# A change to a kernel

A Trainium2 kernel in raw Bass. Each change is traced through the code before it is run; then its result is given, and at the end why.

## The inputs

From the reference program:

~~~python
kernel_name = 'mk_xattn_seq_d2_seqx_r8_12c2cf'
~~~

The reference program's inputs, by name, type and shape:

~~~text
x: float32 [8, 256, 256]
ctx_2048: float32 [8, 64, 256]
mask_BxS2_ik0: int32 [8, 64]
L0_xattn_ln1_scale: float32 [256]
L0_xattn_ln1_offset: float32 [256]
L0_xattn_wq1: float32 [256, 2048]
L0_xattn_bq1: float32 [2048]
L0_xattn_wk1: float32 [256, 2048]
L0_xattn_bk1: float32 [2048]
L0_xattn_wv1: float32 [256, 2048]
L0_xattn_bv1: float32 [2048]
L0_xattn_wo1: float32 [2048, 256]
L0_xattn_bo1: float32 [256]
L0_xattn_bias_k1: float32 [1, 1, 16, 128]
L0_xattn_bias_v1: float32 [1, 1, 16, 128]
L0_xattn_ln2_scale: float32 [256]
L0_xattn_ln2_offset: float32 [256]
L0_xattn_wq2: float32 [256, 2048]
L0_xattn_bq2: float32 [2048]
L0_xattn_wk2: float32 [256, 2048]
L0_xattn_bk2: float32 [2048]
L0_xattn_wv2: float32 [256, 2048]
L0_xattn_bv2: float32 [2048]
L0_xattn_wo2: float32 [2048, 256]
L0_xattn_bo2: float32 [256]
L0_xattn_bias_k2: float32 [1, 1, 16, 128]
L0_xattn_bias_v2: float32 [1, 1, 16, 128]
L0_xattn_ln_mlp_scale: float32 [256]
L0_xattn_ln_mlp_offset: float32 [256]
L0_xattn_w_fc1: float32 [256, 1024]
L0_xattn_b_fc1: float32 [1024]
L0_xattn_w_fc2: float32 [1024, 256]
L0_xattn_b_fc2: float32 [256]
L1_xattn_q_w: float32 [256, 256]
L1_xattn_q_b: float32 [256]
L1_xattn_kv_w: float32 [256, 512]
L1_xattn_kv_b: float32 [512]
L1_xattn_out_w: float32 [256, 256]
L1_xattn_out_b: float32 [256]
L1_xattn_postnorm_w: float32 [256]
L1_xattn_mlp_w1: float32 [256, 1024]
L1_xattn_mlp_b1: float32 [1024]
L1_xattn_mlp_w2: float32 [1024, 256]
L1_xattn_mlp_b2: float32 [256]
~~~

## The kernel

This version passes the check below. Parts that the changes do not touch are left out, as marked.

~~~python
from contextlib import ExitStack
import concourse.bass as bass
from concourse import mybir
F32 = mybir.dt.float32
BF16 = mybir.dt.bfloat16
I32 = mybir.dt.int32
ALU = mybir.AluOpType
ACT = mybir.ActivationFunctionType
AX = mybir.AxisListType
P = 128
B, Q, T, D = 8, 256, 64, 256
H, K = 16, 128
DC = D // P
QT = Q // P
NU = B * QT
# ... lines 16 to 20 left out
F = 4 * D
FC = F // P
H1, DH = 16, 16
N1 = Q + T
LAYERS = 2
# ... lines 26 to 31 stand in the diff
ROWS_1 = ROW_MASK + 1
ROWS_2 = ROW_MASK + 2
def build_program(nc, a, out):
    with ExitStack() as ctx:
        def sb(name, shape, dt=F32, c=ctx):
            return c.enter_context(nc.sbuf_tensor(name, shape, dt))
        sems = {}
        def sem(name):
            if name not in sems:
                sems[name] = ctx.enter_context(nc.semaphore(name))
            return sems[name]
        ps = ctx.enter_context(nc.psum_tensor("ps", [P, 8, 512], F32))
        bank = [ps[:, i, :] for i in range(8)]
        x_sb = sb("x_sb", [P, NU, D])
        ctxT = sb("ctxT", [P, DC, BT])
        ident = sb("ident", [P, P])
        mhalf = sb("mhalf", [P, 1])
        eps = sb("eps", [P, 2])
        tick = sb("tick", [P, 1])
        stats = sb("stats", [P, 2, 6])
# ... lines 52 to 63 stand in the diff
        bvc = sb("bvc", [P, LAYERS, H], c=regA)
        biaskc = sb("biaskc", [P, LAYERS, H], c=regA)
        biasvc = sb("biasvc", [P, LAYERS, H], c=regA)
        rows16 = sb("rows16", [H, LAYERS, 3, K], c=regA)
        prod16 = sb("prod16", [H, K], c=regA)
# ... lines 69 to 88 left out
        regB = ExitStack()
        y_sb = sb("y_sb", [P, NU, D], c=regB)
        hM = sb("hM", [P, 2, DC, 512], c=regB)
        gT = sb("gT", [P, 2, FC, 512], c=regB)
# ... lines 93 to 96 left out
        ow = sb("ow", [P, DC, D], c=regB)
        qbc = sb("qbc", [P, DC], c=regB)
        kbc = sb("kbc", [P, DC], c=regB)
        vbb = sb("vbb", [P, D], c=regB)
        obb = sb("obb", [P, D], c=regB)
        mask_i = sb("mask_i", [B, T], I32, c=regB)
        mask_f = sb("mask_f", [B, T], c=regB)
        mask_g = sb("mask_g", [B, T], c=regB)
        mask_row = sb("mask_row", [B, N1], BF16, c=regB)
        latT = sb("latT", [P, DC, Q], c=regB)
        ctxd = sb("ctxd", [P, DC, 2, T], c=regB)
        proj = sb("proj", [P, 2, DC, N1], c=regB)
        part = sb("part", [P, 2, DC, 3, N1], BF16, c=regB)
        Qst = sb("Qst", [ROWS_2, 2, H1, Q], BF16, c=regB)
        Kst = sb("Kst", [ROWS_2, 2, H1, N1], BF16, c=regB)
        vlat = sb("vlat", [P, 2, 2, H1, 2, DH], c=regB)
        vctx = sb("vctx", [P, 2, H1, 2, DH], c=regB)
        mx1 = sb("mx1", [P, 2, QT, H1], c=regB)
        nmx = sb("nmx", [H1, 2, Q], BF16, c=regB)
        plat = gT[:].rearrange("p s (a i) n -> p s a i n", i=4)[:, 0]
        pctx = sb("pctx", [P, 2, 2, Q], c=regB)
        pv_raw = sb("pv_raw", [P, 4, Q], c=regB)
# ... lines 119 to 130 stand in the diff
            return wstage[:, i, 256 + m * P:256 + (m + 1) * P]
        def wv_h(i, c):
            return wstage[:, i, 512 + c * K:512 + (c + 1) * K]
        def wo_h(i, lo=0, hi=D):
            return wstage[:, i, 768 + lo:768 + hi]
        uprod = p_sb[:, 0:DC * K].rearrange("p (c k) -> p c k", c=DC)
        c_sb = pn[0:H, 0:B * T1]
        WK5 = WK[:].rearrange("p m b (h t) -> p m b h t", t=T1)
        mlpw = [(w[:, 0:DC * F].rearrange("p (c f) -> p c f", c=DC), w[:, DC * F:].rearrange("p (c d) -> p c d", c=FC))
# ... lines 140 to 142 left out
        def unit(layer, k, qt):
            return NU * layer + QT * k + qt + 1
# ... lines 145 to 149 left out
        def wait(eng, s, value):
            if isinstance(value, int) and value <= 0:
# ... lines 152 to 154 left out
        def _(sp):
            sp.dma_start(ctxT[:], a["ctxT"].rearrange("(c p) n -> p c n", p=P)).then_inc(sem("ctx_in"), 16)
            def small_loads():
# ... lines 158 to 162 left out
                ):
                    sp.dma_start(dst, src).then_inc(sem("small_in"), 16)
# ... lines 165 to 196 left out
            for layer in range(LAYERS):
# ... lines 198 to 201 left out
                if layer == 0:
                    sp.dma_start(x_sb[:], x_dram).then_inc(sem("x_in"), 16)
                wait(sp, "av_mm", NU * layer)
# ... lines 205 to 211 left out
            for n in range(2):
                if n == 1:
                    sp.wait_ge(sem("av_mm"), NU * LAYERS)
                    sp.wait_ge(sem("logit_mm"), NU * LAYERS)
                    sp.wait_ge(sem("resid_done"), NU * LAYERS)
                w1, w2 = mlpw[n]
                sp.dma_start(w1, a[f"w1_{n}"].rearrange("(c p) f -> p c f", p=P)).then_inc(sem(f"mlpw_in{n}"), 16)
                sp.dma_start(w2, a[f"w2_{n}"].rearrange("(c p) d -> p c d", p=P)).then_inc(sem(f"mlpw_in{n}"), 16)
# ... lines 220 to 227 left out
            for dst, src in loads:
                sp.dma_start(dst, src).then_inc(sem("l1w_in"), 16)
# ... lines 230 to 241 left out
            def stack_in(k, s):
# ... lines 243 to 257 left out
                sp.dma_start(Kst[ROW_MASK:ROW_MASK + 1, s, :, :],
                             mrows[bass.ds(b, 1), :].unsqueeze(1).broadcast_to([1, H1, N1])).then_inc(sem(f"stack_in{s}"), 16)
# ... lines 260 to 280 left out
            for n in range(4):
                sp.wait_ge(sem("fc2_done"), 16 + 4 * (n + 1))
                sp.dma_start(out_dram[:, 4 * n:4 * n + 4, :], x_sb[:, 4 * n:4 * n + 4, :]).then_inc(sem("out_done"), 16)
            sp.wait_ge(sem("out_done"), 64)
        @block.gpsimd
        def _(pool):
            nc.gpsimd.memset(ident[:], 0.0).then_inc(sem("ident_zero"), 1)
# ... lines 288 to 295 left out
            def root(n, s, e):
                pool.wait_ge(sem("var_done"), n)
# ... lines 298 to 300 left out
                nc.gpsimd.tensor_tensor(rstd[:, s, :], vareps[:, s, :], mhalf[:], ALU.pow).then_inc(sem("rstd_done"), 1)
# ... lines 302 to 305 left out
            pool.wait_ge(sem("av_mm"), NU * LAYERS)
            pool.wait_ge(sem("logit_mm"), NU * LAYERS)
            pool.wait_ge(sem("resid_done"), NU * LAYERS)
# ... lines 309 to 326 left out
        def _(pe):
            def mm(o, w, r, start=True, stop=True):
                return pe.matmul(o, w, r, start=start, stop=stop)
# ... lines 330 to 385 left out
            def turn_h(layer, k, qt):
                n = unit(layer, k, qt)
                pe.wait_ge(sem("z_done"), n)
# ... lines 389 to 391 left out
                ins.then_inc(sem("h_mm"), 1)
# ... lines 393 to 415 left out
            def turn_p(layer, b, qt):
                n = unit(layer, b, qt)
                pe.wait_ge(sem("pn_done"), n)
                wait(pe, "resid_done", n - 1)
                pe.transpose(bank[7][0:H, D:D + P], pn[:, NPAIR * P:], ident[:])
                for j in range(NPAIR):
                    ins = pe.transpose(bank[4 + j // 4][:, (j % 4) * P:(j % 4 + 1) * P], pn[:, j * P:(j + 1) * P], ident[:])
                    if j % 4 == 3:
                        ins.then_inc(sem("p_mm"), 1)
            def pv(layer, b, qt):
                n = unit(layer, b, qt)
                for j in range(NPAIR):
                    if j % 4 == 0:
# ... lines 429 to 438 stand in the diff
                    pe.wait_ge(sem("resid_done"), NU * layer)
                    pe.wait_ge(sem("c_done"), layer)
                    pe.wait_ge(sem("vwb_done"), layer)
                for e in range(2):
# ... lines 443 to 456 left out
                for s in range(2):
                    for qt in range(QT):
                        att_unit(layer, 0, s, qt, first=(s == 0 and qt == 0))
                with pe.Fori(1, B // 2 - 1) as k2:
                    for s in range(2):
                        for qt in range(QT):
                            att_unit(layer, k2, s, qt)
                for s in range(2):
                    for qt in range(QT):
                        att_unit(layer, B // 2 - 1, s, qt, last=(s == 1 and qt == 1))
                if layer < LAYERS - 1:
                    pe.wait_ge(sem("sub_done"), NU * (layer + 1))
                    pe.wait_ge(sem("c_done"), layer + 1)
# ... lines 470 to 476 stand in the diff
                    wait(pe, "hM_done", 2 * (4 * n + t))
# ... lines 478 to 484 stand in the diff
                    for f in range(FC):
# ... lines 486 to 493 stand in the diff
                        wait(pe, "fc2_done", r - 1)
# ... lines 495 to 518 stand in the diff
                b = k * 2 + s
                pe.wait_ge(sem("xlat_done"), b + 1)
                if not known_int(b, 3):
                    pe.wait_ge(sem("attn_done"), b - 2)
                elif b:
                    pe.wait_ge(sem("vc_done"), b)
                for u in range(2):
                    for m in range(DC):
                        ins = pe.transpose(bank[1][:, m * Q + u * P:m * Q + (u + 1) * P], z_sb[:, u, m * P:(m + 1) * P], ident[:])
                ins.then_inc(sem("lat_t_mm"), 1)
            def q_product(k, s, between=nothing):
                b = k * 2 + s
                pe.wait_ge(sem("latT_done"), b + 1)
                for m in range(DC):
                    for c in range(DC):
                        ins = mm(bank[1][:, m * Q:(m + 1) * Q], qw[:, c, m * P:(m + 1) * P], latT[:, c, :], c == 0, c == DC - 1)
                        if (m, c) == (DC - 1, DC - 1):
                            ins.then_inc(sem("q_mm"), 1)
                        between()
# ... lines 538 to 544 stand in the diff
                    if m:
                        pe.wait_ge(sem("q_read"), b + 1)
                    for c in range(DC):
                        mm(bank[m][:, 0:Q], kw[:, c, m * P:(m + 1) * P], latT[:, c, :], c == 0, c == DC - 1)
                        between()
                    for c in range(DC):
                        ins = mm(bank[m][:, Q:N1], kw[:, c, m * P:(m + 1) * P], ctxT[:, c, bass.ds(b * T, T)], c == 0, c == DC - 1)
                    ins.then_inc(sem("kk_mm"), 1)
            def v_latents(k, s):
                b = k * 2 + s
                pe.wait_ge(sem("k_read"), 2 * b + 1)
                wait(pe, "nmx_done", b)
                for u in range(2):
                    for c in range(DC):
                        ins = mm(bank[0][:, u * D:(u + 1) * D], latT[:, c, u * P:(u + 1) * P], vw[:, c, :], c == 0, c == DC - 1)
                ins.then_inc(sem("vl_mm"), 1)
            def v_context(k, s):
                b = k * 2 + s
                pe.wait_ge(sem("k_read"), 2 * b + 2)
                pe.wait_ge(sem("ctxd_done"), b + 1)
                for c in range(DC):
                    ins = mm(bank[1][:, 0:D], ctxd[:, c, :, :].rearrange("p r t -> p (r t)"), vw[:, c, :], c == 0, c == DC - 1)
                ins.then_inc(sem("v_mm"), 1)
            def max_rounds(k, s, first, end):
                b = k * 2 + s
                for r in range(first, end):
# ... lines 571 to 573 left out
                    wait(pe, "mx_done", b * 32 + r - 1)
                    mm(bank[4 + r % 2][:, 0:N1], Qst[0:ROWS_1, s, h, qt * P:(qt + 1) * P], Kst[0:ROWS_1, s, h, :]
                       ).then_inc(sem("max_mm"), 1)
# ... lines 577 to 586 stand in the diff
            def second_context(k, s, g):
                b = k * 2 + s
                if g == 0:
                    pe.wait_ge(sem(f"nmx_in{s}"), k * 16 + 16)
                wait(pe, "pctx_done", b * 4 + g)
                for i in range(4):
                    h = 4 * g + i
                    ins = mm(bank[6][64 * (i % 2):64 * (i % 2) + 64, (i // 2) * Q:(i // 2 + 1) * Q],
                             Kst[0:ROWS_2, s, h, Q:N1], Qst[0:ROWS_2, s, h, :])
                ins.then_inc(sem("ctxp_mm"), 1)
            def second_latents(k, s, g, e):
                b = k * 2 + s
                wait(pe, "plat_done", b * 8 + 2 * g + e)
                for i in range(2):
                    h = 4 * g + 2 * e + i
                    for c in range(2):
                        ins = mm(bank[2 + i][:, c * Q:(c + 1) * Q], Kst[0:ROWS_2, s, h, c * P:(c + 1) * P], Qst[0:ROWS_2, s, h, :])
                ins.then_inc(sem("lat_mm"), 1)
            def values_product(k, s, g, between=nothing):
# ... lines 606 to 609 left out
                wait(pe, "raw_done", b * 4 + g)
                o = [bank[7][32 * i:32 * i + 32, 0:Q] for i in range(4)]
                for c in range(2):
                    for i in range(4):
                        h = 4 * g + i
                        mm(o[i], vlat[:, s, c, h, :, :].rearrange("p r d -> p (r d)"), plat[:, g % 2, i, c * Q:(c + 1) * Q], c == 0, False)
                    between()
                for i in range(4):
                    h = 4 * g + i
                    rows = slice(64 * (i % 2), 64 * (i % 2) + 64)
                    ins = mm(o[i], vctx[rows, s, h, :, :].rearrange("p r d -> p (r d)"), pctx[rows, g % 2, i // 2, :], False, True)
                ins.then_inc(sem("o_mm"), 1)
                between()
            def turn_pv(b):
                pe.wait_ge(sem("raw_done"), b * 4 + 4)
                near_end = isinstance(b, int)
# ... lines 626 to 628 left out
                wait(pe, "y_read", b)
                for u in range(2):
                    for g in range(4):
                        ins = pe.transpose(bank[u][:, g * P:(g + 1) * P], pv_raw[:, g, u * P:(u + 1) * P], ident[:])
                ins.then_inc(sem("pv_turned"), 1)
            def turn_attn(b):
                pe.wait_ge(sem("attn_done"), b + 1)
                for c in range(DC):
# ... lines 637 to 650 stand in the diff
                before = k * 2 + s - 1
                taken = [0]
                def maxima(rounds=1):
                    if ahead:
                        end = min(taken[0] + rounds, 32)
                        max_rounds(*one, taken[0], end)
                        taken[0] = end
                if ahead:
                    v_latents(*one)
                    v_context(*one)
                second_context(k, s, 0)
                second_latents(k, s, 0, 0)
                if behind:
                    turn_pv(before)
                second_latents(k, s, 0, 1)
                second_context(k, s, 1)
                if ahead > 1:
# ... lines 668 to 698 stand in the diff
                    turn_max(*one)
                values_product(k, s, 3)
            pe.wait_ge(sem("gelu_done"), FC * 4)
# ... lines 702 to 704 left out
            for s in range(2):
                latents(0, s)
                q_product(0, s)
# ... lines 708 to 713 left out
            for s in range(2):
                l1_step(0, s, behind=(s == 1))
            with pe.Fori(1, B // 2 - 1) as k:
                for s in range(2):
# ... lines 718 to 731 stand in the diff
                n = NPAIR * layer + j
                g = 2 * n + i
                act.wait_ge(sem("k_mm"), g + 1)
                if not (isinstance(g, int) and g < 2):
                    act.wait_ge(sem("kfold_mm"), g - 1)
                nc.scalar.activation(kT[:, i, :], bank[0], ACT.Identity, bias=bkc[:, layer, bass.ds(j * 2 + i, 1)]
# ... lines 738 to 740 left out
                nc.scalar.activation(vT[:, i, :], bank[1], ACT.Identity, bias=bvc[:, layer, bass.ds(j * 2 + i, 1)]
                                     ).then_inc(sem("vT_done"), 1)
            def kv_pair(layer, j, first=False):
# ... lines 744 to 747 left out
                for q in range(4):
                    act.wait_ge(sem("vfold_mm"), 4 * n + q + 1)
                    nc.scalar.activation(VW[:, 2 * q:2 * q + 2, bass.ds(j, 1), :].rearrange("p b o d -> p b (o d)"),
                                         bank[(5, 6, 7, 5)[q]].rearrange("p (b d) -> p b d", b=2), ACT.Copy
                                         ).then_inc(sem("vw_done"), 1)
            def turned_h(layer, k, qt):
                n = unit(layer, k, qt)
                act.wait_ge(sem("h_mm"), n)
                if not (isinstance(n, int) and n <= 2):
                    act.wait_ge(sem("logit_mm"), n - 2)
                for m in range(DC):
                    ins = nc.scalar.activation(hT[:, qt, m, :], bank[6][:, m * P:(m + 1) * P], ACT.Identity,
                                               bias=lnsc[:, layer, 1, m:m + 1], scale=lnsc[:, layer, 0, m:m + 1])
# ... lines 761 to 771 left out
            def att_unit(layer, b, qt, first=False, last=False):
# ... lines 773 to 778 left out
                nc.scalar.activation(p_sb[:], p_sb[:], ACT.Exp, scale=float(K) ** -0.5
                                     ).then_inc(sem("exp_done"), 1)
            act.wait_ge(sem("small_in"), 16 * 9)
            act.wait_ge(sem("pool_const"), 1)
            for layer in range(LAYERS):
# ... lines 784 to 789 left out
                nc.scalar.activation(VWb[0:H, :], bank[4][0:H, 0:D], ACT.Copy).then_inc(sem("vwb_done"), 1)
                turned_h(layer, 0, 0)
                for qt in range(QT):
                    att_unit(layer, 0, qt, first=(qt == 0))
                with act.Fori(1, B - 1) as b:
                    for qt in range(QT):
                        att_unit(layer, b, qt)
                for qt in range(QT):
                    att_unit(layer, B - 1, qt, last=(qt == 1))
# ... lines 799 to 805 stand in the diff
                    if t >= 2:
                        act.wait_ge(sem("fc1_mm"), FC * (4 * n + t - 1))
                    for m in range(DC):
                        nc.scalar.activation(hM[:, t % 2, m, :], bank[6 + m], ACT.Identity,
                                             bias=lnsc[:, LAYERS + n, 1, m:m + 1], scale=lnsc[:, LAYERS + n, 0, m:m + 1]
                                             ).then_inc(sem("hM_done"), 1)
                turned(0)
                for t in range(4):
                    for f in range(FC):
# ... lines 815 to 831 stand in the diff
                nc.scalar.activation(latT[:], bank[1].rearrange("p (c q) -> p c q", c=DC), ACT.Copy
                                     ).then_inc(sem("latT_done"), 1)
            def biased(b, e):
# ... lines 835 to 840 left out
                for m in range(DC):
                    if e == 0:
                        src, bias, width = bank[1][:, m * Q:(m + 1) * Q], qbc[:, m:m + 1], Q
                    else:
                        act.wait_ge(sem("kk_mm"), b * 2 + m + 1)
                        src, bias, width = bank[m][:, 0:N1], kbc[:, m:m + 1], N1
                    nc.scalar.activation(proj[:, e, m, 0:width], src, ACT.Identity, bias=bias)
                    ins = nc.scalar.activation(part[:, e, m, 0, 0:width], src, ACT.Identity, bias=bias)
                    if e == 1:
                        ins.then_inc(sem("k_read"), 1)
# ... lines 851 to 857 left out
            def turned_attn(b):
                act.wait_ge(sem("attn_turned"), b + 1)
                nc.scalar.activation(aT[:], bank[0].rearrange("p (c q) -> p c q", c=DC), ACT.Copy
                                     ).then_inc(sem("aT_done"), 1)
# ... lines 862 to 867 left out
            def exp_latents(b, g, e):
                act.wait_ge(sem("lat_mm"), b * 8 + 2 * g + e + 1)
                nc.scalar.activation(plat[:, g % 2, 2 * e:2 * e + 2, :], ps[:, 2:4, :], ACT.Exp,
                                     scale=1.0 / DH).then_inc(sem("plat_done"), 1)
            def raw(b, g):
# ... lines 873 to 875 left out
                nc.scalar.activation(pv_raw[:, g, :], bank[7][:, 0:Q], ACT.Copy).then_inc(sem("raw_done"), 1)
            def l1_step(b, ahead=2, behind=True, latents_left=True):
                exp_context(b, 0)
                exp_latents(b, 0, 0)
                exp_latents(b, 0, 1)
                if ahead > 1:
                    turned_latents(b + 2)
                if behind:
                    turned_attn(b - 1)
                exp_context(b, 1)
                if ahead > 1:
                    biased(b + 2, 0)
                exp_latents(b, 1, 0)
                raw(b, 0)
                if ahead > 1:
                    second_part(b + 2, 0)
# ... lines 892 to 899 stand in the diff
                exp_latents(b, 2, 1)
                if latents_left:
                    latents(b + 3)
                exp_context(b, 3)
                exp_latents(b, 3, 0)
                exp_latents(b, 3, 1)
# ... lines 906 to 917 left out
            for b in range(2):
                l1_step(b, behind=(b == 1))
            with act.Fori(2, B - 3) as b:
# ... lines 921 to 928 stand in the diff
            def row_stats(n, s, row):
                if not (isinstance(n, int) and n <= 2):
                    dve.wait_ge(sem("z_done"), n - 2)
                V.bn_stats(stats[:, s, :], row).then_inc(sem("stats_done"), 1)
                dve.wait_ge(sem("stats_done"), n)
                V.memset(tick[:], 0.0)
                V.bn_aggr(meanvar[:, s, :], stats[:, s, :]).then_inc(sem("var_done"), 1)
            def row_norm(n, s, row):
                dve.wait_ge(sem("rstd_done"), n)
                if not (isinstance(n, int) and n <= 2):
                    dve.wait_ge(sem("h_mm"), n - 2)
                V.tensor_scalar(z_sb[:, s, :], row, meanvar[:, s, 0:1], rstd[:, s, :], ALU.subtract, ALU.mult
                                ).then_inc(sem("z_done"), 1)
            def x_row(b, qt):
                return x_sb[:, bass.ds(b * QT + qt, 1), :].rearrange("p o d -> p (o d)")
# ... lines 944 to 965 left out
            def key_constants(layer):
# ... lines 967 to 970 left out
                for e in range(2):
# ... lines 972 to 975 left out
                    V.tensor_reduce(cconst[:, layer, e:e + 1], prod16[:], AX.X, ALU.add).then_inc(sem("prod16_done"), 1)
# ... lines 977 to 979 left out
                V.tensor_scalar(c3[:, :, 0:T], bank[0][0:H, :].rearrange("h (b t) -> h b t", t=T),
                                cconst[:, layer, 0:1], None, ALU.add).then_inc(sem("c_done"), 1)
                V.tensor_copy(c3[:, :, T], cconst[:, layer, 1:2].broadcast_to([H, B])).then_inc(sem("cp"), 1)
                dve.wait_ge(sem("c_done"), layer + 1)
                for j in range(3):
# ... lines 985 to 987 left out
                    if j < 2:
                        ins.then_inc(sem("cp"), 1)
                        dve.wait_ge(sem("cp"), n + 2)
                        V.tensor_tensor(c_sb, c_sb, c_parts[:, j, :], ALU.subtract).then_inc(sem("cp"), 1)
# ... lines 992 to 994 left out
            def residual(layer, b, qt):
                n = unit(layer, b, qt)
                dve.wait_ge(sem("av_mm"), n)
                V.tensor_tensor(x_row(b, qt), bank[7][:, 0:D], x_row(b, qt), ALU.add).then_inc(sem("resid_done"), 1)
            def att_unit(layer, b, qt, first=False, last=False):
                n = unit(layer, b, qt)
                if not last:
                    row_stats(n + 2, qt, x_row(b + 1, qt))
# ... lines 1003 to 1007 left out
                V.tensor_tensor(p_sb[:].rearrange("p (g h t) -> p g h t", g=NG, t=T1), s4,
                                mx[:, qt, :].rearrange("p (g h) -> p g h", g=NG).unsqueeze(3).broadcast_to([P, NG, H // NG, T1]),
                                ALU.subtract).then_inc(sem("sub_done"), 1)
                if not last:
                    row_norm(n + 2, qt, x_row(b + 1, qt))
                dve.wait_ge(sem("exp_done"), n)
                p3 = p_sb[:].rearrange("p (h t) -> p h t", t=T1)
                V.tensor_reduce(sm[:], p3, AX.X, ALU.add).then_inc(sem("sum_done"), 1)
# ... lines 1016 to 1018 left out
                wait(dve, "p_mm", 2 * n - 2)
                V.tensor_tensor(pn[:, NPAIR * P:], p3[:, :, T], rs[:], ALU.mult)
                V.tensor_tensor(pn[:, 0:NPAIR * P].rearrange("p (h t) -> p h t", t=T), p3[:, :, 0:T],
# ... lines 1022 to 1027 stand in the diff
                wait(dve, "logit_mm", NU * layer)
                wait(dve, "p_mm", 2 * NU * layer)
                for e in range(2):
                    kv_pair(layer, 0, e)
# ... lines 1032 to 1038 left out
                wait(dve, "resid_done", NU * layer)
                for qt in range(QT):
                    row_stats(unit(layer, 0, qt), qt, x_row(0, qt))
                    row_norm(unit(layer, 0, qt), qt, x_row(0, qt))
                for qt in range(QT):
                    att_unit(layer, 0, qt, first=(qt == 0))
                with dve.Fori(1, B - 1) as b:
                    for qt in range(QT):
# ... lines 1047 to 1077 stand in the diff
                        r = 4 * (4 * n + t) + i
# ... lines 1079 to 1095 stand in the diff
            dve.wait_ge(sem("row_zero"), 1)
            V.tensor_copy(mask_f[:], mask_i[:]).then_inc(sem("mask_step"), 1)
            dve.wait_ge(sem("mask_step"), 1)
            V.tensor_scalar(mask_g[:], mask_f[:], 0.0, MASKED, ALU.is_equal, ALU.mult).then_inc(sem("mask_step"), 1)
# ... lines 1100 to 1102 left out
            def split(k, s, e, step):
                b = k * 2 + s
                rest = proj[:, e, :, 0:(Q, N1)[e]]
                parts = part[:, e, :, :, 0:(Q, N1)[e]]
                if step == 0:
                    dve.wait_ge(sem(("q_read", "k_read")[e]), (b + 1, 2 * b + 2)[e])
                    V.tensor_tensor(rest, rest, parts[:, :, 0, :], ALU.subtract).then_inc(sem(("q_rest", "k_rest")[e]), 1)
                else:
                    dve.wait_ge(sem(("q_second", "k_second")[e]), b + 1)
                    V.tensor_tensor(parts[:, :, 2, :], rest, parts[:, :, 1, :], ALU.subtract
                                    ).then_inc(sem(("qpart_done", "kpart_done")[e]), 1)
# ... lines 1114 to 1130 left out
            def max_rounds(k, s, first, end):
                b = k * 2 + s
                for r in range(first, end):
                    qt, h = r // H1, r % H1
                    dve.wait_ge(sem("max_mm"), b * 32 + r + 1)
                    V.tensor_reduce(mx1[:, s, qt, h:h + 1], bank[4 + r % 2][:, 0:N1], AX.X, ALU.max
                                    ).then_inc(sem("mx_done"), 1)
            def negated_maxima(k, s):
                b = k * 2 + s
                dve.wait_ge(sem("mxt_mm"), b + 1)
                V.tensor_scalar(nmx[:, s, :], bank[0][0:H1, 0:Q], -1.0, None, ALU.mult).then_inc(sem("nmx_done"), 1)
            def normalised(b):
# ... lines 1143 to 1146 left out
                V.tensor_tensor(attn[:].rearrange("p u (h d) -> p u h d", d=DH), heads[:, :, :, 0:DH],
                                rsum[:].unsqueeze(3).broadcast_to([P, QT, H1, DH]), ALU.mult).then_inc(sem("attn_done"), 1)
            def output(b):
                row = [y_sb[:, bass.ds(b * QT + u, 1), :].rearrange("p o d -> p (o d)") for u in range(2)]
                for u in range(2):
                    ins = V.tensor_tensor(row[u], x_row(b, u), obb[:], ALU.add)
                ins.then_inc(sem("ybias_done"), 1)
                dve.wait_ge(sem("ybias_done"), b + 1)
                dve.wait_ge(sem("y_mm"), b + 1)
                for u in range(2):
                    ins = V.tensor_tensor(row[u], bank[0][:, u * D:(u + 1) * D], row[u], ALU.add)
                ins.then_inc(sem("y_read"), 1)
            def l1_step(k, s, ahead=2, behind=True):
                one = (k + s, 1 - s)
                two = (k + 1, s)
                before = k * 2 + s - 1
                def maxima(first, end):
                    if ahead:
                        max_rounds(*one, first, end)
                if ahead:
                    v_latents(*one)
# ... lines 1168 to 1189 stand in the diff
                for e in range(2):
                    for step in range(2):
                        split(0, s, e, step)
                if s == 0:
# ... lines 1194 to 1197 left out
            for s in range(2):
                l1_step(0, s, behind=(s == 1))
            with dve.Fori(1, B // 2 - 1) as k:
                for s in range(2):
# ... lines 1202 to 1211 stand in the diff
    from concourse.bass_utils import run_bass_kernel_spmd
    v = {k: np.asarray(x) for k, x in inputs.items()}
    def cols(n, width=P):
        return v[n].reshape(-1, width).T
    arrays = {"x": v["x"], "ctxT": v["ctx_2048"].reshape(BT, D).T, "mask": v["mask_BxS2_ik0"]}
    l0 = "L0_xattn_"
    for n in range(LAYERS):
        wq, wk, wv, wo = (v[f"{l0}w{c}{n + 1}"] for c in "qkvo")
        by_head = lambda w: w.reshape(DC, P, H, K).transpose(2, 1, 0, 3).reshape(H, P, DC * K)
        arrays[f"whead{n}"] = np.concatenate(
            [by_head(wk), wq.reshape(D, H, K).transpose(1, 2, 0), by_head(wv), wo.reshape(H, K, D)], axis=2)
        arrays[f"bq{n}"] = v[f"{l0}bq{n + 1}"].reshape(H, K)
# ... lines 1224 to 1227 left out
    arrays["rows16"] = np.stack([np.stack([v[f"{l0}{c}{n + 1}"].reshape(H, K) for c in ("bq", "bk", "bias_k")], 1)
                                 for n in range(LAYERS)], 1)
    arrays["bo"] = np.stack([v[f"{l0}bo{n + 1}"] for n in range(LAYERS)])
    norms = [(v[f"{l0}ln{n}_scale"], v[f"{l0}ln{n}_offset"]) for n in ("1", "2", "_mlp")]
    norms.append((v["L1_xattn_postnorm_w"], np.zeros(D, np.float32)))
# ... lines 1233 to 1252 left out
~~~

## The check

Each version is built for the chip and then run in the instruction-level simulator with its race detector on. The run must end, and the outputs must be finite and agree with the reference within bounds. A version can fail by a data race, a semaphore race, a deadlock, NaN or inf, wrong values, a read of memory that it has not written, or a refusal by the build. The simulator fills memory that was never written with NaN and refuses most reads of bytes that still belong to an earlier tile.

## Change 1, to the kernel above

~~~diff
--- before.py
+++ after.py
@@ -26,6 +26,7 @@
 NPAIR = H // 2
 LN_EPS = 1e-5
 RMS_EPS = 1e-6
+TURN_AFTER = 5
 MASKED = -1e30
 PRODUCTS = [(0, 0), (0, 1), (1, 0), (1, 1), (0, 2), (2, 0)]
 ROW_MASK = len(PRODUCTS) * DH
@@ -52,12 +53,11 @@
         meanvar = sb("meanvar", [P, 2, 2])
         vareps = sb("vareps", [P, 2, 1])
         rstd = sb("rstd", [P, 2, 1])
-        z_sb = sb("z_sb", [P, 2, D])
+        z_sb = sb("z_sb", [P, 4, D])
         lnsc = sb("lnsc", [P, 4, 2, DC])
         b1c = sb("b1c", [P, 2, FC])
         b2bc = sb("b2bc", [P, 2, D])
         stage = sb("stage", [P, 2 * FC * D])
-        stage2 = sb("stage2", [P, 4, K])
         block = ctx.enter_context(nc.Block())
         regA = ExitStack()
         bkc = sb("bkc", [P, LAYERS, H], c=regA)
@@ -119,12 +119,13 @@
         rsum = sb("rsum", [P, QT, H1], c=regB)
         attn = sb("attn", [P, QT, D], c=regB)
         aT = sb("aT", [P, DC, Q], c=regB)
-        squares = sb("squares", [P, D], c=regB)
+        squares = sb("squares", [P, 2, D], c=regB)
         regB.close()
         qparts = nc.dram_tensor("qparts", (2, DC * P, 3, Q), BF16, kind="Internal").ap()
         kparts = nc.dram_tensor("kparts", (2, DC * P, 3, N1), BF16, kind="Internal").ap()
         mrows = nc.dram_tensor("mrows", (B, N1), BF16, kind="Internal").ap()
         wstage = stage[:].rearrange("p (s n) -> p s n", s=4)
+        stage2 = z_sb[:, 2:4, :].rearrange("p u (i k) -> p (u i) k", k=K)
         def wk_h(i, c):
             return wstage[:, i, c * K:(c + 1) * K]
         def wqT_h(i, m):
@@ -429,10 +430,10 @@
                         pe.wait_ge(sem("pT_done"), 2 * (n - 1) + j // 4 + 1)
                     mm(bank[7][:, 0:D], pT[:, j, :], VW[:, bass.ds(b, 1), j, :].rearrange("p o d -> p (o d)"), j == 0, False)
                 mm(bank[7][:, 0:D], pTb[0:H + 1, :], VWb[:], False, True).then_inc(sem("av_mm"), 1)
-            pe.wait_ge(sem("small_in"), 16 * 9)
             for layer in range(LAYERS):
                 if not layer:
                     kv_products(0, 0, 0, 0)
+                    pe.wait_ge(sem("small_in"), 16 * 9)
                 else:
                     pe.wait_ge(sem("pT_done"), 2 * NU * layer)
                     pe.wait_ge(sem("hT_done"), NU * layer)
@@ -470,7 +471,9 @@
                     kv_products(layer + 1, 0, 0, 0)
                 turn_p(layer, B - 1, 1)
                 pv(layer, B - 1, 1)
-            def mlp(n):
+            def nothing():
+                pass
+            def mlp(n, between=nothing):
                 w1, w2 = mlpw[n]
                 u0 = NU * (LAYERS + n)
                 def turn(t):
@@ -478,7 +481,7 @@
                     for i in range(4):
                         pe.wait_ge(sem("z_done"), u0 + 4 * t + i + 1)
                         for m in range(DC):
-                            ins = pe.transpose(bank[6 + m][:, i * P:(i + 1) * P], z_sb[:, i % 2, m * P:(m + 1) * P], ident[:])
+                            ins = pe.transpose(bank[6 + m][:, i * P:(i + 1) * P], z_sb[:, i, m * P:(m + 1) * P], ident[:])
                         ins.then_inc(sem("h_mm"), 1)
                 def fc1(t):
                     pe.wait_ge(sem("hM_done"), 2 * (4 * n + t + 1))
@@ -486,8 +489,10 @@
                         g = FC * (4 * n + t) + f
                         wait(pe, "gelu_done", g - 3)
                         for m in range(DC):
-                            ins = mm(bank[f % 4], w1[:, m, f * P:(f + 1) * P], hM[:, t % 2, m, :], m == 0, m == DC - 1)
+                            ins = mm(bank[2 + f % 4], w1[:, m, f * P:(f + 1) * P], hM[:, t % 2, m, :], m == 0, m == DC - 1)
                         ins.then_inc(sem("fc1_mm"), 1)
+                        if t < 3 and f == TURN_AFTER:
+                            turn(t + 1)
                 def fc2(t):
                     for i in range(4):
                         r = 4 * (4 * n + t) + i
@@ -495,24 +500,21 @@
                         for f in range(FC):
                             if i == 0:
                                 pe.wait_ge(sem("gelu_done"), FC * (4 * n + t) + f + 1)
-                            ins = mm(bank[4 + i % 2][:, 0:D], gT[:, t % 2, f, i * P:(i + 1) * P], w2[:, f, :], f == 0, f == FC - 1)
+                            ins = mm(bank[i % 2][:, 0:D], gT[:, t % 2, f, i * P:(i + 1) * P], w2[:, f, :], f == 0, f == FC - 1)
                         ins.then_inc(sem("fc2_mm"), 1)
                 pe.wait_ge(sem(f"mlpw_in{n}"), 32)
                 turn(0)
-                for t in range(4):
+                fc1(0)
+                between()
+                for t in range(1, 4):
                     fc1(t)
-                    if t < 3:
-                        turn(t + 1)
-                    if t:
-                        fc2(t - 1)
+                    fc2(t - 1)
                 fc2(3)
             pe.wait_ge(sem("sub_done"), NU * LAYERS)
             pe.wait_ge(sem("pT_done"), 2 * NU * LAYERS)
             pe.wait_ge(sem("hT_done"), NU * LAYERS)
             pe.wait_ge(sem("resid_done"), NU * LAYERS)
             mlp(0)
-            def nothing():
-                pass
             def known_int(b, limit):
                 return isinstance(b, int) and b < limit
             def latents(k, s):
@@ -538,7 +540,7 @@
             def k_product(k, s, between=nothing):
                 b = k * 2 + s
                 if not known_int(b, 3):
-                    pe.wait_ge(sem("y_read"), b - 2)
+                    pe.wait_ge(sem("aT_done"), b - 2)
                 elif b:
                     pe.wait_ge(sem("vl_done"), b)
                 for m in range(DC):
@@ -577,10 +579,10 @@
             def turn_max(k, s):
                 b = k * 2 + s
                 pe.wait_ge(sem("mx_done"), b * 32 + 32)
-                if isinstance(b, int) and b == B - 1:
+                if known_int(b, 2):
+                    pe.wait_ge(sem("k_read"), 2 * b + 3)
+                else:
                     pe.wait_ge(sem("y_read"), b - 1)
-                else:
-                    pe.wait_ge(sem("k_read"), 2 * b + 3)
                 for qt in range(QT):
                     ins = pe.transpose(bank[0][0:H1, qt * P:(qt + 1) * P], mx1[:, s, qt, :], ident[:])
                 ins.then_inc(sem("mxt_mm"), 1)
@@ -637,14 +639,15 @@
                     for u in range(2):
                         ins = pe.transpose(bank[0][:, c * Q + u * P:c * Q + (u + 1) * P], attn[:, u, c * P:(c + 1) * P], ident[:])
                 ins.then_inc(sem("attn_turned"), 1)
-            def out_product(b, between=nothing):
+            def out_product(b, u, between=nothing):
                 pe.wait_ge(sem("aT_done"), b + 1)
-                for u in range(2):
-                    for c in range(DC):
-                        ins = mm(bank[0][:, u * D:(u + 1) * D], aT[:, c, u * P:(u + 1) * P], ow[:, c, :], c == 0, c == DC - 1)
-                        if (u, c) == (1, DC - 1):
-                            ins.then_inc(sem("y_mm"), 1)
-                        between()
+                if not (isinstance(b, int) and b + 3 >= B):
+                    pe.wait_ge(sem("k_read"), 2 * b + 7)
+                for c in range(DC):
+                    ins = mm(bank[0][:, u * D:(u + 1) * D], aT[:, c, u * P:(u + 1) * P], ow[:, c, :], c == 0, c == DC - 1)
+                    if (u, c) == (1, DC - 1):
+                        ins.then_inc(sem("y_mm"), 1)
+                    between()
             def l1_step(k, s, ahead=2, behind=True):
                 one = (k + s, 1 - s)
                 two = (k + 1, s)
@@ -668,31 +671,33 @@
                     latents(*two)
                 if behind:
                     turn_attn(before)
+                if ahead > 1:
+                    q_product(*two)
                 maxima(2)
-                if ahead > 1:
-                    q_product(*two, maxima)
                 second_latents(k, s, 1, 0)
                 maxima()
-                if behind:
-                    out_product(before, maxima)
                 values_product(k, s, 0, maxima)
                 second_latents(k, s, 1, 1)
                 maxima()
                 if ahead > 1:
                     k_product(*two, maxima)
+                second_latents(k, s, 2, 0)
+                maxima(2)
                 second_context(k, s, 2)
-                maxima()
-                second_latents(k, s, 2, 0)
                 maxima()
                 values_product(k, s, 1, maxima)
                 second_latents(k, s, 2, 1)
-                maxima()
+                maxima(2)
                 second_context(k, s, 3)
                 maxima()
+                if behind:
+                    out_product(before, 0, maxima)
                 second_latents(k, s, 3, 0)
                 maxima(2)
+                if behind:
+                    out_product(before, 1, maxima)
                 second_latents(k, s, 3, 1)
-                maxima()
+                maxima(2)
                 values_product(k, s, 2, maxima)
                 maxima(32)
                 if ahead:
@@ -718,14 +723,16 @@
                     l1_step(k, s)
             for s in range(2):
                 l1_step(B // 2 - 1, s, ahead=1 - s)
+            def last_output():
+                turn_attn(B - 1)
+                for u in range(2):
+                    out_product(B - 1, u)
+                pe.wait_ge(sem("y_read"), B)
             turn_pv(B - 1)
-            turn_attn(B - 1)
-            out_product(B - 1)
-            pe.wait_ge(sem("y_read"), B)
+            pe.wait_ge(sem("mx_done"), 32 * B)
             pe.wait_ge(sem("plat_done"), 8 * B)
             pe.wait_ge(sem("pctx_done"), 4 * B)
-            pe.wait_ge(sem("raw_done"), 4 * B)
-            mlp(1)
+            mlp(1, last_output)
         @block.scalar
         def _(act):
             def kv_biases(layer, j, i):
@@ -799,7 +806,7 @@
                 if layer < LAYERS - 1:
                     kv_biases(layer + 1, 0, 0)
                 turned_p(layer, B - 1, 1)
-            def mlp(n, func):
+            def mlp(n, func, between=None):
                 def turned(t):
                     u0 = NU * (LAYERS + n)
                     act.wait_ge(sem("h_mm"), u0 + 4 * t + 4)
@@ -815,17 +822,19 @@
                         act.wait_ge(sem("fc1_mm"), FC * (4 * n + t) + f + 1)
                         if f == 0 and t >= 2:
                             act.wait_ge(sem("fc2_mm"), 4 * (4 * n + t - 1))
-                        nc.scalar.activation(gT[:, t % 2, f, :], bank[f % 4], func, bias=b1c[:, n, f:f + 1]
+                        nc.scalar.activation(gT[:, t % 2, f, :], bank[2 + f % 4], func, bias=b1c[:, n, f:f + 1]
                                              ).then_inc(sem("gelu_done"), 1)
-                    if t < 3:
-                        turned(t + 1)
+                        if t < 3 and f == TURN_AFTER:
+                            turned(t + 1)
+                    if t == 0 and between:
+                        between()
             act.wait_ge(sem("av_mm"), NU * LAYERS)
             act.wait_ge(sem("logit_mm"), NU * LAYERS)
             act.wait_ge(sem("resid_done"), NU * LAYERS)
             mlp(0, ACT.Gelu)
             def latents(b):
                 wait(act, "lat_t_mm", b)
-                nc.scalar.activation(z_sb[:], x_sb[:, bass.ds(b * QT, QT), :], ACT.Copy).then_inc(sem("xlat_done"), 1)
+                nc.scalar.activation(z_sb[:, 0:QT, :], x_sb[:, bass.ds(b * QT, QT), :], ACT.Copy).then_inc(sem("xlat_done"), 1)
             def turned_latents(b):
                 act.wait_ge(sem("lat_t_mm"), b + 1)
                 wait(act, "vl_mm", b)
@@ -892,8 +901,8 @@
                 exp_latents(b, 1, 1)
                 if ahead > 1:
                     biased(b + 2, 1)
+                exp_latents(b, 2, 0)
                 exp_context(b, 2)
-                exp_latents(b, 2, 0)
                 raw(b, 1)
                 if ahead > 1:
                     second_part(b + 2, 1)
@@ -921,8 +930,7 @@
                 l1_step(b)
             for b in range(B - 3, B):
                 l1_step(b, ahead=min(2, B - 1 - b), latents_left=False)
-            turned_attn(B - 1)
-            mlp(1, ACT.Gelu_apprx_tanh)
+            mlp(1, ACT.Gelu_apprx_tanh, lambda: turned_attn(B - 1))
         @block.vector
         def _(dve):
             V = nc.vector
@@ -1022,6 +1030,30 @@
                                 rs[:].unsqueeze(2).broadcast_to([P, H, T]), ALU.mult).then_inc(sem("pn_done"), 1)
                 if not first:
                     residual(layer, b if qt else b - 1, 1 - qt)
+            def norm_rows(n, src, units):
+                def stats_of(i):
+                    u = NU * (LAYERS + n) + i + 1
+                    if n == 0:
+                        row_stats(u, i % 2, src[:, i, :])
+                    else:
+                        dve.wait_ge(sem("z_done"), u - 2)
+                        V.tensor_tensor_reduce(squares[:, i % 2, :], src[:, i, :], src[:, i, :], 1.0 / D, 0.0, ALU.mult, ALU.add,
+                                               meanvar[:, i % 2, 1:2]).then_inc(sem("var_done"), 1)
+                def rows_of(i):
+                    u = NU * (LAYERS + n) + i + 1
+                    dve.wait_ge(sem("rstd_done"), u)
+                    dve.wait_ge(sem("h_mm"), u - (2 if i < 2 else 4))
+                    if n == 0:
+                        ins = V.tensor_scalar(z_sb[:, i % 4, :], src[:, i, :], meanvar[:, i % 2, 0:1], rstd[:, i % 2, :],
+                                              ALU.subtract, ALU.mult)
+                    else:
+                        ins = V.tensor_scalar(z_sb[:, i % 4, :], src[:, i, :], rstd[:, i % 2, :], None, ALU.mult)
+                    ins.then_inc(sem("z_done"), 1)
+                for i in units:
+                    stats_of(i)
+                    if i > units[0]:
+                        rows_of(i - 1)
+                rows_of(units[-1])
             dve.wait_ge(sem("small_in"), 16 * 9)
             dve.wait_ge(sem("x_in"), 16)
             for layer in range(LAYERS):
@@ -1047,31 +1079,10 @@
                         att_unit(layer, b, qt)
                 for qt in range(QT):
                     att_unit(layer, B - 1, qt, last=True)
+                if layer == LAYERS - 1:
+                    norm_rows(0, x_sb, range(4))
                 residual(layer, B - 1, 1)
-            def norms(n, src):
-                def one(i):
-                    u = NU * (LAYERS + n) + i + 1
-                    if n == 0:
-                        row_stats(u, i % 2, src[:, i, :])
-                    else:
-                        dve.wait_ge(sem("z_done"), u - 2)
-                        V.tensor_tensor_reduce(squares[:], src[:, i, :], src[:, i, :], 1.0 / D, 0.0, ALU.mult, ALU.add,
-                                               meanvar[:, i % 2, 1:2]).then_inc(sem("var_done"), 1)
-                def two(i):
-                    u = NU * (LAYERS + n) + i + 1
-                    if n == 0:
-                        row_norm(u, i % 2, src[:, i, :])
-                    else:
-                        dve.wait_ge(sem("rstd_done"), u)
-                        dve.wait_ge(sem("h_mm"), u - 2)
-                        V.tensor_scalar(z_sb[:, i % 2, :], src[:, i, :], rstd[:, i % 2, :], None, ALU.mult
-                                        ).then_inc(sem("z_done"), 1)
-                return one, two
-            def mlp(n, src, dst):
-                one, two = norms(n, src)
-                for i in range(4):
-                    one(i)
-                    two(i)
+            def mlp(n, src, dst, between=None):
                 def added(t):
                     for i in range(4):
                         u = 4 * t + i
@@ -1079,17 +1090,16 @@
                         V.tensor_tensor(dst[:, u, :], dst[:, u, :], b2bc[:, n, :], ALU.add).then_inc(sem("bias_done"), 1)
                         dve.wait_ge(sem("bias_done"), r + 1)
                         dve.wait_ge(sem("fc2_mm"), r + 1)
-                        ins = V.tensor_tensor(dst[:, u, :], bank[4 + i % 2][:, 0:D], dst[:, u, :], ALU.add)
+                        ins = V.tensor_tensor(dst[:, u, :], bank[i % 2][:, 0:D], dst[:, u, :], ALU.add)
                         ins.then_inc(sem("fc2_done"), 1)
                 for t in range(4):
                     if t < 3:
-                        for i in range(4):
-                            one(4 * t + 4 + i)
-                            two(4 * t + 4 + i)
+                        norm_rows(n, src, range(4 * t + 4, 4 * t + 8))
+                    if t == 0 and between:
+                        between()
                     if t:
                         added(t - 1)
                 added(3)
-            dve.wait_ge(sem("resid_done"), NU * LAYERS)
             mlp(0, x_sb, x_sb)
             dve.wait_ge(sem("fc2_done"), 16)
             dve.wait_ge(sem("l1w_in"), 16 * 9)
@@ -1168,22 +1178,22 @@
                     v_context(*one)
                 if behind:
                     normalised(before)
-                maxima(0, 9)
+                maxima(0, 2)
                 if ahead > 1:
                     split(*two, 0, 0)
-                maxima(9, 12)
+                maxima(2, 7)
+                if ahead > 1:
+                    split(*two, 0, 1)
+                maxima(7, 14)
+                if ahead > 1:
+                    split(*two, 1, 0)
+                maxima(14, 19)
+                if ahead > 1:
+                    split(*two, 1, 1)
+                maxima(19, 28)
                 if behind:
                     output(before)
-                maxima(12, 15)
-                if ahead > 1:
-                    split(*two, 0, 1)
-                maxima(15, 22)
-                if ahead > 1:
-                    split(*two, 1, 0)
-                maxima(22, 26)
-                if ahead > 1:
-                    split(*two, 1, 1)
-                maxima(26, 32)
+                maxima(28, 32)
                 if ahead:
                     negated_maxima(*one)
             for s in range(2):
@@ -1202,10 +1212,9 @@
                     l1_step(k, s)
             for s in range(2):
                 l1_step(B // 2 - 1, s, ahead=1 - s)
+            norm_rows(1, y_sb, range(4))
             normalised(B - 1)
-            output(B - 1)
-            dve.wait_ge(sem("y_read"), B)
-            mlp(1, y_sb, x_sb)
+            mlp(1, y_sb, x_sb, lambda: output(B - 1))
 def kernel(**inputs):
     import numpy as np
     import concourse.bacc as bacc
~~~

### Trace

1. The hunks in order.
 - Constant `TURN_AFTER = 5`.
 - `z_sb` grows to [P,4,D]; `stage2` becomes a view of `z_sb[:, 2:4]`; `squares` gets two slots.
 - PE: the `small_in` wait moves behind the first `kv_products`.
 - PE `mlp`: `z_sb` slot i, fc1 on banks 2..5, fc2 on banks 0..1, `turn(t+1)` inside fc1 after f=5, `between` after fc1(0).
 - PE layer 1: `k_product` waits `aT_done`; `turn_max` waits `y_read` for b>=2; `out_product` is split by u with a `k_read` wait; the step is reordered; the tail moves into `last_output`.
 - ACT: matching banks, `turned` inside, `between`, `exp_latents(2,0)` before `exp_context(2)`.
 - DVE: `norm_rows`, early norms, `maxima` ranges, `output` late, tail.

2. `stage2`. 2*256 = 512 floats, viewed as (2·2) × 128 = [P,4,K], the old shape. Question: does layer 0 use `z_sb[:,2:4]` otherwise? `row_norm` writes slots s = qt, 0 or 1, and `turn_h` uses qt. New MLP rows i=2,3 write slots 2,3 in `norm_rows(0, x_sb, range(4))`, after the last `att_unit` of layer 1. The stage2 users are unprinted; the last fold of layer 1 precedes the attention units, whose logits need it. Row 2 of norms also waits `h_mm >= u-4`. Closed as far as printed.

3. `small_in` wait. `kv_products(0,0,0,0)` is a matmul of staged weights and `ctxT`; its own waits are in unprinted lines. `ident` is not needed by a projection, and the nine small loads are biases and the like. `ctx_in` is a separate semaphore. No printed line shows a small operand there.

4. MLP 0 rows. With NU=16, LAYERS=2: u0=32. `norm_rows(0)`: `stats_of(0)`, u=33, slot 0: `row_stats` waits `z_done >= 31`. `stats_of(1)`, u=34, then `rows_of(0)`: `rstd_done >= 33`, `h_mm >= 31`, writes slot 0. `stats_of(2)`, u=35 waits `z_done >= 33`: rows_of(0) issued just before, good. `rows_of(2)`: `h_mm >= 31`; writes slot 2. `rows_of(3)`, i=3: `h_mm >= 32`. These come from layer 1 `turn_h`, 32 in all. For i=0: `h_mm >= 31` means slot 0's last reader (unit 31, qt 0) has gone; i=1: `h_mm >= 32`. Good. Second tile, i=4: u=37, slot 0, `h_mm >= 33`, the transpose of row 0. i=7: u=40, `h_mm >= 36`. Right.
 x rows 0..3 are batches 0 and 1, whose `residual` completed long before; DVE same-engine visibility was waited by `av_mm`/`pn` chains, since `resid_done` increments and PE `turn_p` waits `resid_done >= n-1`, which DVE sees through `p_mm`. Good.

5. Does the early norm deadlock with the last residual? Norm rows 0..3 need `rstd_done` 33..36 from Pool. Pool has `pool.wait_ge(sem("av_mm"), NU * LAYERS)` and likewise `logit_mm` and `resid_done >= 32` before lines left out. `root(n,s,e)` is defined before that; where root for 33..36 is issued matters. The Pool code is unchanged by the diff. If those waits precede root(33), DVE blocks: `rows_of(0)` waits `rstd_done >= 33`, Pool waits `resid_done >= 32`, and the 32nd residual follows `norm_rows` on DVE. Lines 302 to 305 contain the root calls before the waits, four lines, and 309 to 326 the rest.

6. Testing step 5 on the base. Why does Pool wait for `av_mm`, `logit_mm`, `resid_done`? ACT and SP do the same before touching regB space or mlp. In the base, DVE ran `dve.wait_ge(sem("resid_done"), NU * LAYERS)` and then the norms, so either placement of the roots was fine there. The three waits guard region B (Pool's memsets of Kst, Qst, vlat and so on, reused over region A). The MLP 0 roots need `rstd`, `vareps`, `var_done`, which are outside both regions. The four lines 302–305 would hold roots of attention, for instance a loop for `NU*LAYERS` and possibly a loop for MLP 0 with its own epsilon index `e`; a Fori with slot loop takes about three lines. With `e` 0 for LN_EPS in both, one loop over 48 units may cover everything, as layer norms 0..47 all use the same LN_EPS. MLP 1's e=1 roots (49..64) would follow the region B memsets. If the loop covered only 32, the roots of 33..48 would sit among 309–326. The deciding lines are left out; the printed lines do not place the roots after the wait.

7. PE `mlp` banks. `turn(0)` writes banks 6,7. Bank 7 held the `pv` output, guarded by `resid_done >= 32`; bank 6 by `hT_done`. fc1(0) uses banks 2..5: `pT_done >= 64` covers 4,5, `sub_done >= 32` the logits. fc1 f=0..3 wait `gelu_done >= g-3`: g=4 needs 1, bank 2 again. At f=5 `turn(1)` waits `hM_done >= 2*(4n+1)` per line 477 with t=1, that is 2: `turned(0)` done. ACT runs gelu f=0..5, then `turned(1)`, which needs `h_mm` 40; PE issues turn(1) after fc1 f=5. PE needs gelu ≤ 2 by then. No cycle. `z_done` 37..40 need `h_mm` 33..36 from turn(0). DVE does `norm_rows(4..7)` before anything else. Good. `turned(2)` in t=1 waits `fc1_mm >= FC*1` for hM slot 0: met.
 fc2(0) waits r-1 on `fc2_done` for banks 0,1; `added(0)` runs after `norm_rows(8..11)`, whose `z_done` needs `h_mm` 37..40 from turn(1). Good. gT slot t%2 for t=2 waits `fc2_mm >= 4`: PE issues fc1(2) then fc2(1); fc2(0) came before fc1(2). f=0 gelu of t=2 thus closes.

8. MLP 0 to layer 1. `latents` on ACT writes slots 0:2 with 2 units; PE transposes of slot u<2. `latents(b)` for b=0: earlier readers of z_sb by `h_mm` were seen by ACT through `h_mm >= 48`. Layer 1 banks 2,3 for `lat_mm` and 4,5 for maxima: the `gelu_done >= FC*4` wait covers 2..5. Banks 0,1 now hold fc2 results: latents(0) writes bank 1. Row 15 goes to bank 1, read by DVE until `fc2_done` 16. The PE line after the gelu wait is left out (702–704), but ACT's `latents` reads x_sb after MLP 0 and must be ordered behind `fc2_done`; `xlat_done` then carries that. x rows 0,1 alone need only `fc2_done` 2, however; whichever threshold stands there is unseen. Bank 0 first gets k_product(0), whose wait is none for b=0. Base fc2 used 4,5, with max rounds needing that wait, which is probably in 702–704.

9. Layer 1 bank 0 order in one step (step B, one=B+1, two=B+2, before=B-1): v_latents(one) waits `nmx_done`; turn_pv(before) banks 0,1 with `y_read`; turn_attn(before) bank 0; k_product(two) m=0 bank 0 waits `aT_done >= b-2` with b=B+2, that is B: aT of B-1 read. Good. out_product(before): `k_read >= 2b+7` with b=B-1: 2(B+2)+1, the first k_read of B+2. Good. turn_max(one): `y_read >= (B+1)-1` = B. Good. For b=1, step 0: `k_read >= 5` is b=2's m=0. Good. v_latents(B+2) next step: `nmx_done` B+2. Good.
 Bank 1: out_product uses only bank 0. turn_pv(before) writes bank 1 after v_context(one), read by DVE or Pool via unseen waits at 626–628. q_product now runs after turn_attn with `latT_done`; latents(two) waits `attn_done >= b-2` = B, so bank 1 of turn_pv is read. Good. b=7: at step 6, ahead=1, out_product(5): b+3=8>=B, skip, fine. Step 5: ahead 2, b=4, `k_read` 15 for b=7. Good.

10. DVE/PE interlock. PE rounds before `split(0,0)`: maxima(2)=2; DVE `maxima(0,2)`. PE before k_product: 2+1+values (3 calls)+1 = 7; DVE needs `q_rest` at 2 and the second step at 7. k_product's second m needs `q_read` and `k_read` from ACT. k_product calls between 2×2=4: 11 total, then 2 →13, context 1 →14; DVE `split 1,0` after 14 wants `k_read` 2b+2. Values(1): 17; +2=19. ACT `second_part(b+2,0)` waits on `q_rest`; PE by then issued the second products ACT precedes. Then +1=20, out_product(0): 2 →22; 2→24; out 1: 2→26; +2=28; DVE `output` after 28 needs `y_mm`: issued before round 27. Values(2) rounds reach 31, then maxima(32). DVE after output does 28..32. PE round r=30 waits `mx_done` for r-1 parity, so PE stalls until output ends; no reverse dependency. ACT order exp_latents(2,0), exp_context(2) matches PE second_latents(2,0), second_context(2).

11. Tail. DVE `norm_rows(1, y_sb, range(4))`, u=49..52: `stats_of(0)` waits `z_done >= 47`; `stats_of(2)` waits 49. `rows_of` waits `h_mm >= 47`. z_sb slot 0,1 was since used by latents; DVE is behind `lat_t_mm` through maxima. y rows 0..3 are done by `y_read`. Squares slots are now two, closing a write overlap. PE `turn(0)` banks 6,7: `raw_done` 32 by turn_pv; bank 6 `pctx_done`. ACT's gelu of fc1(0) writes gT slot 0, which aliases `plat`; values_product readers finish before `raw_done`, ACT's own. Banks 4,5: `mx_done` 32·B.
 turn_pv(7), then turn(0) needs z rows from DVE, before `normalised(7)`; no cycle. turn(1) in fc1(0) needs `norm_rows(4..7)`, which follows `normalised(7)`, needing `pv_turned` already issued. Then `last_output`: turn_attn(7); ACT `between` after t=0; out_product; `output(7)` after norm_rows(4..7). PE waits `y_read >= 8`, then fc1(1), fc2(0) on banks 0,1. Norm rows 14,15 read y after output. `added` writes x_sb while `output` read x_sb earlier. Closed.

12. Pool side of MLP 1: roots 49.. after its other duties. If some Pool task follows `attn_done` 8 or `pv_turned` in the reciprocal path, order is unseen; rows 0..3 precede `normalised`. The riskiest access is the early `rows_of` wait on `rstd_done >= 33` ahead of the last residual, which hangs only if Pool's unprinted root calls follow its `resid_done` wait; nothing printed puts them there. Bank reuse closes by `aT_done`, `k_read` and `y_read`. The forecast is a pass, with the Pool order as the remaining hang risk.

Verdict before the run: it passes the check (chance of passing: 66 in 100).

### Result

The version passed the check.

## Why change 1 passed

A near version failed with a data race:

~~~text
RaceCondition: Single-core race (core 0)
WRITE(squares) without proper synchronization with prior op WRITE(squares) which is DVE instruction #1002, but this WRITE is only synchronized with DVE instructions through #999.
Prior Instruction I-8446 : DVE TENSOR_TENSOR_REDUCE wait:S[z_done]>=47 out=[dt.float32@squares_set:[[256, 128], [1, 256]], dt.float32@meanvar_set+1:[[4, 128], [1, 1]]] in=[dt.float32@y_sb_set:[[4096, 128], [1, 256]], dt.float32@y_sb_set:[[4096, 128], [1, 256]], 0, 0.00390625] isa_opcode=174 verify=True op_name=TENSOR_TENSOR_REDUCE rd1_en=True subdim=0 shape=CustomDveShape.TTSS imm2=0.0 row=1 perf_max=0 stateful=False 
[cut]
~~~

From that version to this one:

~~~diff
--- before.py
+++ after.py
@@ -120,5 +120,5 @@
         attn = sb("attn", [P, QT, D], c=regB)
         aT = sb("aT", [P, DC, Q], c=regB)
-        squares = sb("squares", [P, D], c=regB)
+        squares = sb("squares", [P, 2, D], c=regB)
         regB.close()
         qparts = nc.dram_tensor("qparts", (2, DC * P, 3, Q), BF16, kind="Internal").ap()
@@ -431,8 +431,8 @@
                     mm(bank[7][:, 0:D], pT[:, j, :], VW[:, bass.ds(b, 1), j, :].rearrange("p o d -> p (o d)"), j == 0, False)
                 mm(bank[7][:, 0:D], pTb[0:H + 1, :], VWb[:], False, True).then_inc(sem("av_mm"), 1)
-            pe.wait_ge(sem("small_in"), 16 * 9)
             for layer in range(LAYERS):
                 if not layer:
                     kv_products(0, 0, 0, 0)
+                    pe.wait_ge(sem("small_in"), 16 * 9)
                 else:
                     pe.wait_ge(sem("pT_done"), 2 * NU * layer)
@@ -1038,5 +1038,5 @@
                     else:
                         dve.wait_ge(sem("z_done"), u - 2)
-                        V.tensor_tensor_reduce(squares[:], src[:, i, :], src[:, i, :], 1.0 / D, 0.0, ALU.mult, ALU.add,
+                        V.tensor_tensor_reduce(squares[:, i % 2, :], src[:, i, :], src[:, i, :], 1.0 / D, 0.0, ALU.mult, ALU.add,
                                                meanvar[:, i % 2, 1:2]).then_inc(sem("var_done"), 1)
                 def rows_of(i):
~~~

The easiest place to break is the scratch operand of `V.tensor_tensor_reduce` in `norm_rows(1, y_sb, range(4))`. The new loop issues `stats_of(0)`, `stats_of(1)`, `rows_of(0)`, `stats_of(2)`. The first two reduces wait only on old rows: `z_done >= 47` and `z_done >= 48`. Neither covers the first reduce.

The near version wrote one `squares[:]`. Its message names the first reduce, waiting `S[z_done]>=47`, as the prior write (#1002), and says the next write is synchronized only through #999. The later write is cut off; it is likely `stats_of(1)`, u = 50.

Here `squares[:, i % 2, :]` separates neighbours. The next write of slot 0 is `stats_of(2)`, which waits `z_done >= 49`. That increment comes from `rows_of(0)`, which waited `rstd_done >= 49`, and Pool's `root` waits `var_done`, raised by the first reduce. The chain orders the two writes.

The base also had one `squares`. There `two(i)` stood between the reduces, and its `rstd_done` wait ordered them.

The rule, that two DVE writes of the same bytes need proper synchronization even on one engine, comes from the message. No printed line reads `squares`, so harm on a chip is doubtful and was not run. The near diff also moves the `small_in` wait, which the message does not concern.

The trace in hindsight. The forecast was right. The deciding step is 11, with "Squares slots are now two, closing a write overlap". It names the real risk and its line, but does not trace the chain through `rstd_done` and `var_done` that makes reuse of a slot safe. Step 12 instead ranked the Pool root order as riskiest.

No step's conclusion proves false, but some details are wrong. Step 9 lets Pool read bank 1, which GpSimd cannot do, since it has no access to PSUM. Step 10 says that the second m of `k_product` needs `k_read`, but its printed wait is on `q_read` alone. Step 10 also says that DVE needs `q_rest` at 2, but `split` step 0 waits `q_read` and raises `q_rest`.

Steps 2, 3, 5, 6, 8, 9 and 12 rested on left-out lines, and step 10 guessed the wait inside `second_part`. The result settles that in the simulator the early `rstd_done >= 33` wait does not hang, that the moved `small_in` wait is harmless, and that banks 0 and 1 are ordered into the next layer.

To carry over. When row statistics are issued one row ahead of the normalisation that used to separate them, check every operand the statistics write, unread scratch included: two neighbouring writes need separate slots, a wait that covers the first, or an explicit drain between them.
